# Rescheduling of the ranking, row fetches and first expert groups across the last attention slots and the epilogue

A Trainium2 kernel in raw Bass, reviewed for correctness before it was run.

## The reference

~~~python
import numpy as np
import jax
import jax.numpy as jnp
def _softmax(x, axis=-1):
    return jax.nn.softmax(x, axis=axis)
def _gelu(x):
    return jax.nn.gelu(x, approximate=True)
def _silu(x):
    return jax.nn.silu(x)
def _sigmoid(x):
    return jax.nn.sigmoid(x)
def _layernorm(x, axis=-1, eps=1e-05):
    m = jnp.mean(x, axis=axis, keepdims=True)
    v = jnp.var(x, axis=axis, keepdims=True)
    return (x - m) / jnp.sqrt(v + eps)
def _scatter_add(tgt, idx, src, axis=0):
    return tgt.at[idx].add(src)
def _segment_sum(src, seg, n):
    return jax.ops.segment_sum(src, seg, n)
kernel_name = 'mk_prb_d1_jaxref_r4_e89807'
def setup_inputs(seed: int=0):
    np.random.seed(seed)
    _w = jnp.asarray
    def _L0_attn_setup():
        import jax, jax.numpy as jnp
        import numpy as np
        B, T, D, H, R = (1, 1024, 256, 16, 64)
        HD = D // H
        STD = 0.02
        def _low_rank_proj(x, a, b):
            mid = jnp.einsum('btd,hdr->bhtr', x, a)
            return jnp.einsum('bhtr,hrd->bhtd', mid, b)
        key = jax.random.key(seed)
        ks = jax.random.split(key, 8)
        return {'hidden_states': jax.random.normal(ks[0], (B, T, D), jnp.float32), 'q_a': STD * jax.random.normal(ks[1], (H, D, R), jnp.float32), 'q_b': STD * jax.random.normal(ks[2], (H, R, HD), jnp.float32), 'k_a': STD * jax.random.normal(ks[3], (H, D, R), jnp.float32), 'k_b': STD * jax.random.normal(ks[4], (H, R, HD), jnp.float32), 'v_w': STD * jax.random.normal(ks[5], (D, D), jnp.float32), 'v_b': jnp.zeros((D,), jnp.float32), 'o_w': STD * jax.random.normal(ks[6], (D, D), jnp.float32), 'o_b': jnp.zeros((D,), jnp.float32)}
    _L0_attn_in = _L0_attn_setup()
    def _L0_ffn_setup():
        import jax, jax.numpy as jnp
        import numpy as np
        N_EXPERT_CAPACITY = 2
        key = jax.random.key(seed)
        k1, k2, k3, k4 = jax.random.split(key, 4)
        B, S, D, E, F = (8, 256, 256, 8, 512)
        x = jax.random.normal(k1, (B, S, D), dtype=jnp.float32)
        choice_w = jax.random.uniform(k2, (E, D), dtype=jnp.float32, minval=-1.0, maxval=1.0) * (1.0 / np.sqrt(D))
        w1 = jax.random.uniform(k3, (E, D, F), dtype=jnp.float32, minval=-1.0, maxval=1.0) * (1.0 / np.sqrt(D))
        w2 = jax.random.uniform(k4, (E, F, D), dtype=jnp.float32, minval=-1.0, maxval=1.0) * (1.0 / np.sqrt(F))
        return {'x': x, 'choice_w': choice_w, 'w1': w1, 'w2': w2}
    _L0_ffn_in = _L0_ffn_setup()
    _d = {'L0_attn_hidden_states': _L0_attn_in['hidden_states'], 'L0_attn_q_a': _L0_attn_in['q_a'], 'L0_attn_q_b': _L0_attn_in['q_b'], 'L0_attn_k_a': _L0_attn_in['k_a'], 'L0_attn_k_b': _L0_attn_in['k_b'], 'L0_attn_v_w': _L0_attn_in['v_w'], 'L0_attn_v_b': _L0_attn_in['v_b'], 'L0_attn_o_w': _L0_attn_in['o_w'], 'L0_attn_o_b': _L0_attn_in['o_b'], 'L0_ffn_choice_w': _L0_ffn_in['choice_w'], 'L0_ffn_w1': _L0_ffn_in['w1'], 'L0_ffn_w2': _L0_ffn_in['w2']}
    _x0 = _d['L0_attn_hidden_states']
    _d['L0_attn_hidden_states'] = jax.random.normal(jax.random.fold_in(jax.random.key(seed), 1), (16, 512, 256), dtype=_x0.dtype)
    del _x0
    return _d
def reference(L0_attn_hidden_states, L0_attn_q_a, L0_attn_q_b, L0_attn_k_a, L0_attn_k_b, L0_attn_v_w, L0_attn_v_b, L0_attn_o_w, L0_attn_o_b, L0_ffn_choice_w, L0_ffn_w1, L0_ffn_w2):
    def _L0_attn_ref(hidden_states, q_a, q_b, k_a, k_b, v_w, v_b, o_w, o_b):
        import jax, jax.numpy as jnp
        import numpy as np
        B, T, D, H, R = (1, 1024, 256, 16, 64)
        HD = D // H
        STD = 0.02
        def _low_rank_proj(x, a, b):
            mid = jnp.einsum('btd,hdr->bhtr', x, a)
            return jnp.einsum('bhtr,hrd->bhtd', mid, b)
        Bc, Tc, Dc = hidden_states.shape
        q = _low_rank_proj(hidden_states, q_a, q_b)
        k = _low_rank_proj(hidden_states, k_a, k_b)
        v = hidden_states @ v_w.T + v_b
        v = v.reshape(Bc, Tc, H, HD).transpose(0, 2, 1, 3)
        scale = 1.0 / np.sqrt(HD).astype(np.float32)
        att = jnp.einsum('bhtd,bhsd->bhts', q, k) * scale
        causal = jnp.tril(jnp.ones((Tc, Tc), dtype=bool))
        att = jnp.where(causal[None, None], att, jnp.finfo(att.dtype).min)
        att = jax.nn.softmax(att, axis=-1)
        y = jnp.einsum('bhts,bhsd->bhtd', att, v)
        y = y.transpose(0, 2, 1, 3).reshape(Bc, Tc, Dc)
        return y @ o_w.T + o_b
    def _L0_ffn_ref(x, choice_w, w1, w2):
        import jax, jax.numpy as jnp
        import numpy as np
        N_EXPERT_CAPACITY = 2
        B, S, D = x.shape
        E = choice_w.shape[0]
        k = S * N_EXPERT_CAPACITY // E
        probs = jax.nn.softmax(jnp.einsum('bsd,ed->bse', x, choice_w), axis=-1)
        G, I = jax.lax.top_k(jnp.swapaxes(probs, -1, -2), k)
        x_in = jnp.take_along_axis(x[:, None, :, :], I[..., None], axis=2)
        h = jax.nn.silu(jnp.einsum('bekd,edf->bekf', x_in, w1))
        x_mlp = jnp.einsum('bekf,efd->bekd', h, w2)
        b_idx = jnp.arange(B)[:, None, None]
        out = jnp.zeros_like(x).at[b_idx, I].add(G[..., None] * x_mlp)
        return out
    x = L0_attn_hidden_states
    xn = _layernorm(x, axis=-1)
    x = x + _L0_attn_ref(xn, L0_attn_q_a, L0_attn_q_b, L0_attn_k_a, L0_attn_k_b, L0_attn_v_w, L0_attn_v_b, L0_attn_o_w, L0_attn_o_b) + _L0_ffn_ref(xn, L0_ffn_choice_w, L0_ffn_w1, L0_ffn_w2)
    return x
_drawn_inputs = setup_inputs
def setup_inputs(seed=0):
    import zlib
    import numpy as np
    out = dict(_drawn_inputs(seed))
    spreads = {'L0_attn_v_b': (0.0, 0.292), 'L0_attn_o_b': (0.0, 0.1)}
    factors = {'L0_attn_q_a': 8.0,
     'L0_attn_q_b': 8.0,
     'L0_attn_k_a': 8.0,
     'L0_attn_k_b': 8.0,
     'L0_attn_v_w': 4.8}
    for name, (base, spread) in spreads.items():
        noise = np.random.default_rng([zlib.crc32(name.encode()), seed]).standard_normal(out[name].shape)
        drawn = base * np.exp(spread * noise) if base else spread * noise
        out[name] = jnp.asarray(drawn.astype(out[name].dtype))
    for name, factor in factors.items():
        out[name] = (out[name] * factor).astype(out[name].dtype)
    return out
~~~

## The kernel before

This version passed the check below.

Parts that the change does not touch are left out, as marked.

~~~python
import concourse.bass as bass
from concourse import mybir
from contextlib import ExitStack
B, T, D = 16, 512, 256
H, HD, R = 16, 16, 64
E, F = 8, 512
CAP = T * 2 // E
P = 128
TT, DT, FT = T // P, D // P, F // P
EPS = 1e-5
GH = 4
GB = H // GH
NG = B * GB
UN = 10
TERMS = ((0, 0), (0, 1), (1, 0), (0, 2), (2, 0), (1, 1))
KS = HD * len(TERMS)
SHIFT = 2
NEG = -1e30
GB4 = 4
EG = B // GB4
HB = B // 2
HALF = HB * E
PER_VISIT = HB // GB4
VISITS = 2 * E
PICKS = 8
SCALE = 1.0 / HD ** 0.5
# ... lines 27 to 35 left out
PROJECTIONS = (
# ... lines 37 to 40 left out
SUMS = (
# ... lines 42 to 45 left out
def slot_steps(b, g):
    G = GB * b + g
# ... lines 48 to 59 left out
            continue
        if 0 <= b + ahead < B and (kind, b + ahead) != ("mid", 1):
            put[t].append((kind, b + ahead, k))
    for t, step in routing_steps(G):
        put[t].append(step)
    out = []
    for t in range(UN):
        out += [("scoret", G + 1, t)] * (G + 1 < NG) + [("score", G + 3, t)] * (G + 3 < NG) + put[t]
    return out
RANK_OPS = 3 * (CAP // 8) - 1
RANK_PLACES = [2, 7]
RANK_FIRST = 29
FETCH_PLACES = (0, 2, 4, 6)
FETCH_FIRST = NG - PICKS - 1
RANK_ENDS = {61: (1, 2, 3, 4, 6, 7, 8, 9), 62: (1, 2, 3, 4, 6, 7, 8, 9), 63: (1, 2, 3, 4, 6, 7, 8, 9)}
RANK_LATE = 24
def routing_steps(G):
    out = []
    for half, gates in enumerate((27, NG - 7)):
        if G == gates:
            out += [(5, ("gate_max", half, 0)), (6, ("gate_max", half, 1)), (7, ("gate_exp", half, 0)),
                    (8, ("gate_norm", half, 0)), (9, ("gate_norm", half, 1))]
        if G == gates + 1:
            out += [(0, ("gate_norm", half, 2)), (2, ("rankt", half, 0))]
    if G == 28:
        out += [(3, ("first_row", 0, 0))]
    done = len(RANK_PLACES) * (G - RANK_FIRST)
    if 0 <= done < RANK_OPS:
        out += [(t, ("rank", done + m, 0)) for m, t in enumerate(RANK_PLACES) if done + m < RANK_OPS]
    if G == RANK_FIRST + RANK_OPS // len(RANK_PLACES) + 1:
        out += [(1, ("rows", 0, 0))]
    if G == RANK_FIRST + RANK_OPS // len(RANK_PLACES) + 2:
        out += [(2, ("rowst", 0, 0))]
    done = sum(len(places) for slot, places in RANK_ENDS.items() if slot < G)
    if G in RANK_ENDS:
        out += [(t, ("rank", done + m, 1)) for m, t in enumerate(RANK_ENDS[G])]
        assert sum(map(len, RANK_ENDS.values())) == RANK_LATE
    if NG - G == 5:
        out += [(0, ("w_load", 0, 0))]
    out += [(t, ("moe", step, 0)) for t, step in MOE_EARLY.get(G, ())]
    if 0 <= G - FETCH_FIRST < PICKS - 1:
        out += [(t, ("fetch", G - FETCH_FIRST, m)) for m, t in enumerate(FETCH_PLACES)]
    return out
def prologue_steps():
    foldt = lambda n: [("foldt", n, half) for half in range(2)]
    qk = lambda b, mt: [("qk_first", b, mt), ("qk", b, mt)]
    out = [("warm", 16, 0), ("xload", 0, 0)] + foldt(0) + [("lnstat", 0, 0), ("lnstat", 0, 1)]
    out += [("foldm", 0, 0), ("fold", 0, 0), ("warm", 8, 0)] + foldt(1) + [("lnapply", 0, 0), ("xload", 1, 0), ("warm", 8, 0)]
    out += foldt(2) + [("foldm", 1, 0), ("xt", 0, 0), ("xt", 0, 1), ("fold", 1, 0)] + foldt(3) + [("foldm", 2, 0), ("fold", 2, 0)]
    out += [("qk_first", 0, 0), ("foldm", 3, 0), ("qk", 0, 0), ("fold", 3, 0), ("mid", 0, 0), ("qk_first", 0, 2), ("qk_first", 0, 1)]
    out += [("qk", 0, 2), ("qk", 0, 1), ("mid", 0, 2)] + qk(0, 3) + [("wv", 0, 0), ("wv", 1, 0), ("warm", 10, 0)]
    out += [("stack", 0, 2), ("mid", 0, 1), ("mid", 0, 3), ("lnstat", 1, 0), ("lnstat", 1, 1), ("v", 0, 0), ("v", 0, 1)]
    out += [("wo", 0, 0), ("wo", 1, 0), ("v", 0, 2), ("v", 0, 3), ("lnapply", 1, 0)]
    for t in range(UN):
        out.append(("score", 0, t))
        out += {2: [("xt", 1, 0)], 4: [("xt", 1, 1)], 6: [("bias", 0, 0)], 7: qk(1, 0), 9: qk(1, 2)}.get(t, [])
    for t in range(UN):
        out += [("score", 1, t)] + [("maxt", 0, 0)] * (t == 2) + [("maxd", 0, 0)] * (t == 3)
        out += {1: [("mid", 1, 0)] + qk(1, 1), 4: [("mid", 1, 2)] + qk(1, 3), 6: [("mid", 1, 1)], 8: [("mid", 1, 3)]}.get(t, [])
    for t in range(UN):
        out += [("scoret", 0, t), ("score", 2, t)] + [("maxt", 1, 0)] * (t == 3) + [("maxd", 1, 0)] * (t == 4)
        out += [("ob", 0, 0)] * (t == 5)
    return out
MOE_EARLY = {
    61: ((3, ("w", 0, 0)), (6, ("w_low", 0, 0))),
    62: ((1, ("w", 0, 1)), (4, ("w_low", 0, 1)), (6, ("pick", 0, 0)), (7, ("pick", 0, 1))),
    63: ((0, ("h", 0, 0)), (0, ("h", 0, 1)), (1, ("h", 0, 2)), (8, ("h", 0, 3)))}
def epilogue_steps():
    moe = lambda steps: [("moe", step, 0) for step in steps]
    picks = [("pick", 1, dt) for dt in range(DT)]
    placed = {step for places in MOE_EARLY.values() for _, step in places} | set(picks)
    left = [s for body in range(E) for s in expert_steps(body) if s not in placed]
    return [("xadd", B - 1, 0), ("yt", B - 1, 0)] + [("fetch", PICKS - 1, j) for j in range(GB4)] \
        + [("gather", 0, 0), ("gather", 1, 0), ("yt", B - 1, 1)] + moe(picks) \
        + [("o", B - 1, tt) for tt in range(TT)] + moe(left)
def pair_steps(i):
    return [s for b in (2 * i, 2 * i + 1) for g in range(GB) for s in slot_steps(b, g)]
class Handover:
    def __init__(self, rows, gates, gate_sel, w_raw, picked, w_in, w_view, sel_done, gathered, out_stored,
                 ranked, top, top_row, top_at, first):
        self.rows = rows
        self.gates = gates
        self.gate_sel = gate_sel
        self.w_raw = w_raw
        self.picked = picked
        self.w_in = w_in
        self.w_view = w_view
# ... lines 147 to 173 left out
def build(nc, x, q_a, q_b, k_a, k_b, v_w, v_b, o_w, o_b, choice_w, w1, w2, out):
    fp32, f32r, bf16 = mybir.dt.float32, mybir.dt.float32r, mybir.dt.bfloat16
    i32, u32 = mybir.dt.int32, mybir.dt.uint32
    ALU, ACT, AX = mybir.AluOpType, mybir.ActivationFunctionType, mybir.AxisListType
    PAIRS = B // 2
# ... lines 179 to 189 left out
    S_PAIR = 16
# ... lines 191 to 193 left out
    xn_dram = nc.dram_tensor("xn_rows", (B * T, D), fp32, kind="Internal").ap()
    xn_v = xn_dram.rearrange("(b t p) d -> b p t d", b=B, p=P)
    ctx = ExitStack()
    with ctx:
        def sem(name):
            return ctx.enter_context(nc.semaphore(name))
        def keep(name, shape, dt):
            return ctx.enter_context(nc.sbuf_tensor(name, shape, dt))
# ... lines 202 to 227 left out
        banks = [ctx.enter_context(nc.psum_tensor(f"bank{i}", [P, 512], fp32)) for i in range(8)]
        with ExitStack() as mem:
            def sb(name, shape, dt):
                return mem.enter_context(nc.sbuf_tensor(name, shape, dt))
            first_life = ExitStack()
            def shared_room(name, shape, dt):
                return first_life.enter_context(nc.sbuf_tensor(name, shape, dt))
# ... lines 235 to 324 left out
            gate_exp = sem("gate_exp")
            first_step = sem("first_step")
            causal_done = sem("causal_done")
            ids = sem("ids")
            gate = sb("gate", [P, TT, HALF], fp32)
            gsum = sb("gsum", [P, TT, HB], fp32)
            first_i = [sb(f"first_i{u}", [P, 1], i32) for u in range(3)]
            GATED = 5
            SCORE, SCORET, Y, SHARED = banks[0:3], banks[3:5], banks[5], banks[6:8] + banks[3:6]
            attention = Attention(
                pv_ready, scoret_ready, score_done, exp_done, yraw_done, shared_done,
                filled_so_far[0:2])
            sp_moe, pool_moe, pool_end, act_moe, dve_moe, pe_moe = experts(
                nc, sem, ident, banks, moe, xn_dram, out_rows, room, attention)
            FIRST, PER_PAIR = UN * 3, UN * GB * 2
            def score_bank(u):
                return (u if u < FIRST else (u - FIRST) % PER_PAIR) % 3
            def score_back(u):
                return next(d for d in range(1, 6) if score_bank(u - d) == score_bank(u))
            N_CONST = 4
            STACK_DMAS = 16 * 4 * len(TERMS)
            N_WEIGHTS, N_OUT_WEIGHTS = 16 * 3, 16 * 2
            def program(eng, steps_fn):
                steps_fn(every, lambda value, per_pair: value)
            def bank_of(step):
# ... lines 350 to 365 left out
            @block.sync
            def _(sp):
                def first_factors(w, raw, dt):
                    sp.dma_start(fold_raw[w][:, dt, :, :], raw[:, P * dt:P * dt + P, :].rearrange("h p r -> p h r"))\
                        .then_inc(fold_a_in[DT * w + dt], 16)
                def ones():
                    sp.wait_ge(ones_done, 1)
                    for u in range(2):
                        sp.dma_start(kstk[u][KS:KS + SHIFT, :, :], ones_bf[:]).then_inc(ones_in, 16)
                def steps(todo, at):
                    for step in todo:
# ... lines 377 to 379 left out
                        elif kind == "xload":
                            if n >= 1:
                                sp.wait_ge(xn_done, at(n, 2))
                                sp.sem_inc(sp_past, 1)
                            if n == 0:
                                first_factors(0, q_a, 0)
                            sp.dma_start(xln[:], x_v[at(n, 2)]).then_inc(x_in, 16)
                            if n == 0:
                                first_factors(0, q_a, 1)
# ... lines 389 to 391 left out
                        elif kind == "lnapply":
                            sp.wait_ge(xn_done, at(n + 1, 2))
                            sp.sem_inc(sp_past, 1)
                            sp.dma_start(xn_v[at(n, 2)], xn[:]).then_inc(xn_stored, 16)
                        elif kind == "mid":
                            if n >= 2 and k < 2:
                                sp.wait_ge(scoret_ready, UN * (GB * (n - 2) + GB // 2 * (k + 1)))
                                sp.sem_inc(sp_past, 1)
                            sp.wait_ge(lo_done, at(GB * n + turn(k) + 1, 2 * GB))
                            side, m = divmod(k, 2)
                            stk = (qstk, kstk)[side][n % 2]
# ... lines 403 to 408 left out
                        elif kind == "xres":
                            if n >= 1:
                                sp.wait_ge(out_stored, at(16 * n, 32))
                                sp.sem_inc(sp_past, 1)
                            sp.dma_start(xres[:], x_v[at(n, 2)]).then_inc(xres_in, 16)
                        elif kind == "o" and k == TT - 1:
                            sp.wait_ge(shared_done[bank_of(step)], emptied(step, at))
                            sp.sem_inc(sp_past, 1)
                            sp.wait_ge(shared_done[bank_of(("o", n, TT - 2))], emptied(("o", n, TT - 2), at))
                            sp.sem_inc(sp_past, 1)
                            sp.dma_start(out_v[at(n, 2)], xres[:]).then_inc(out_stored, 16)
                        elif kind == "w_load":
                            sp.wait_ge(scoret_ready, UN * GB * (B - 1))
                            for w in range(2):
                                sp.dma_start(moe.w_raw[w], moe.w_view[w][0]).then_inc(moe.w_in[w], 16)
                program(sp, steps)
            @block.gpsimd
            def _(pool):
                nc.gpsimd.memset(ident[:], 0.0).then_inc(zeroed, 1)
                nc.gpsimd.memset(mhalf[:], -0.5).then_inc(consts, 1)
                nc.gpsimd.memset(eps[:], EPS).then_inc(consts, 1)
                pool.wait_ge(zeroed, 1)
                nc.gpsimd.affine_select(out=ident[:], in_=ident[:], compare_op=ALU.not_equal, fill=1.0, base=0,
                                        pattern=[[-1, P]], channel_multiplier=1).then_inc(ident_done, 1)
                nc.gpsimd.memset(ident_bf[:], 0.0).then_inc(zeroed, 1)
                nc.gpsimd.memset(rowmask[:], 0.0).then_inc(zeroed, 1)
                pool.wait_ge(zeroed, 3)
                nc.gpsimd.affine_select(out=ident_bf[:], in_=ident_bf[:], compare_op=ALU.not_equal, fill=1.0, base=0,
                                        pattern=[[-1, P]], channel_multiplier=1).then_inc(consts, 1)
# ... lines 438 to 440 left out
                def steps(todo, at):
                    for step in todo:
# ... lines 443 to 445 left out
                        elif kind == "fetch":
                            if k == 0:
                                if n == 0:
                                    last = ("xt", B - 1, DT - 1)
                                    pool.wait_ge(gate_step[0], GATED + RANK_OPS + 3)
                                    pool.wait_ge(xn_stored, 16 * B)
                                    pool.wait_ge(shared_ready[bank_of(last)], filled(last, at))
                                elif n == 1:
                                    pool.wait_ge(xn_done, B)
                                elif n in (2, 3):
                                    for last in (("v", B - 1, TT - 1), ("qk", B - 1, 3)):
                                        pool.wait_ge(shared_ready[bank_of(last)], filled(last, at))
                                elif n < PICKS - 1:
                                    for m in range(2):
                                        pool.wait_ge(stacked[(B - 1) % 2][m], landed_by(B - 1))
                                else:
                                    pool.wait_ge(scoret_ready, UN * GB * (B - 1))
                            gather(nc, moe, xn_dram, n, k)
                        elif kind == "lnstat" and k == 1:
                            pool.wait_ge(mv_done, at(n + 1, 2))
                            if n >= 1:
                                pool.wait_ge(xn_done, at(n, 2))
                            nc.gpsimd.tensor_tensor(vareps[:], meanvar[:, :, 1], eps[:], ALU.add).then_inc(vareps_done, 1)
                            pool.wait_ge(vareps_done, at(n + 1, 2))
                            nc.gpsimd.tensor_tensor(rstd[:], vareps[:], mhalf[:], ALU.pow).then_inc(rstd_done, 1)
                        elif kind == "mid":
                            pool.wait_ge(mid_done, at(GB * n + turn(k) + 1, 2 * GB))
                            if n >= 1:
                                pool.wait_ge(stacked[(n - 1) % 2][k % 2], landed_by(n - 1))
                            nc.gpsimd.tensor_tensor(qk_part[2][:, k, :], rest_of(n, k), qk_part[1][:, k, :],
                                                    ALU.subtract).then_inc(lo_done, 1)
                        elif kind == "scoret":
                            pool.wait_ge(exp_done, at(UN * n + k + 1, 8 * UN))
                            pool.sem_inc(pool_past1, 1)
                            cols = [col // P for _, _, col, _ in unit_parts(k, True)]
                            unit = probs[n % 2][:, 512 * k:512 * k + 512].rearrange("p (a c) -> p a c", c=P)
                            block = unit[:, 0:1, :] if len(cols) == 1 else unit[:, 0:cols[1] + 1:cols[1], :]
                            nc.gpsimd.affine_select(out=block, in_=block, compare_op=ALU.is_ge, fill=0.0, base=0,
                                                    pattern=[[0, len(cols)], [1, P]], channel_multiplier=-1)\
                                .then_inc(causal_done, 1)
                        elif kind == "xadd":
                            pool.wait_ge(xres_in, at(16 * (n + 1), 32))
                            if n == 0:
                                bias = ("ob", 0, 0)
                                pool.wait_ge(shared_done[bank_of(bias)], emptied(bias, at))
                            nc.gpsimd.tensor_tensor(xres[:], xres[:], ob_all[:].unsqueeze(1).to_broadcast([P, TT, D]),
                                                    ALU.add).then_inc(xres_done, 1)
                program(pool, steps)
                pool_end(pool)
            @block.scalar
            def _(act):
                act.wait_ge(foldb_zero, 1)
                def second_factors(w, raw):
                    for odd in range(2):
                        act.dma_start(foldb[R * odd:R * odd + R, w, :, HD * odd:HD * odd + HD],
                                      raw.rearrange("(c two) r j -> two r c j", two=2)[odd]).then_inc(fold_b_in[w], 16)
                second_factors(0, q_b)
                second_factors(1, k_b)
                def other_weights():
                    act.dma_start(vw_raw, v_w.rearrange("(t p) d -> p t d", p=P)).then_inc(weights_in, 16)
                    act.dma_start(choice_raw, choice_w).then_inc(weights_in, 16)
# ... lines 507 to 509 left out
                def steps(todo, at):
                    for step in todo:
# ... lines 512 to 519 left out
                        elif kind == "rankt":
                            act.wait_ge(shared_ready[p], filled(step, at))
                            if n == 1:
                                act.wait_ge(gate_step[0], GATED + RANK_OPS)
                            nc.scalar.activation(moe.ranked[0][:], src[0:HALF, :], ACT.Copy).then_inc(shared_done[p], 1)
                        elif kind == "foldt" and k == 0:
# ... lines 526 to 577 left out
                        elif kind == "stack":
                            act.wait_ge(lo_done, turn(k) + 1)
                            act.sem_inc(act_past, 1)
                            for t, term in enumerate(TERMS):
                                act.dma_start(kstk[0][t:KS:len(TERMS), 0:H // 2, :], qk_part[term[1]][:, k, :]).then_inc(stacked[0][0], 16)
                        elif kind == "scoret":
                            act.wait_ge(scoret_ready, at(UN * n + k + 1, 8 * UN))
# ... lines 585 to 593 left out
            def _(dve):
# ... lines 595 to 604 left out
                def steps(todo, at):
                    for step in todo:
# ... lines 607 to 639 left out
                        elif kind == "rank":
# ... lines 641 to 643 left out
                            dve.wait_ge(gate_step[k], GATED + n)
                            rank(nc, moe, n).then_inc(gate_step[k], 1)
                        elif kind == "rows":
                            dve.wait_ge(gate_step[0], GATED + RANK_OPS)
# ... lines 648 to 763 left out
            def _(pe):
# ... lines 765 to 783 left out
                def steps(todo, at):
                    for step in todo:
# ... lines 786 to 799 left out
                        elif kind == "rowst":
                            pe.wait_ge(gate_step[0], GATED + RANK_OPS + 2)
                            nc.tensor.transpose(dst[:, 0:HALF], moe.top_row[:], ident[0:HALF, 0:HALF])
                            nc.tensor.transpose(dst[:, HALF:2 * HALF], moe.top[:], ident[0:HALF, 0:HALF])\
# ... lines 804 to 812 left out
                        elif kind == "foldm":
                            if n % DT == 0:
                                pe.wait_ge(fold_b_in[n // DT], 16 * 2)
                            await_units(step, [("foldt", n, half) for half in range(2)], at)
                            for c in range(H // 2):
                                half, r = divmod(c, 4)
# ... lines 819 to 852 left out
                        elif kind == "qk_first":
                            await_units(step, [("xt", n, dt) for dt in range(DT if n >= 1 else 1)]
                                        + [("fold", DT * (k // 2), 0)] * (n == 0), at)
                            qk_passes(dst[:], k, 0)
# ... lines 857 to 899 left out
                        elif kind == "pv":
                            b, g = divmod(n, GB)
                            if k == 0:
# ... lines 903 to 906 left out
                                if g == 0:
                                    await_units(step, [("v", b, tt) for tt in range(TT)], at)
                                if n >= 1:
                                    pe.wait_ge(yraw_done, at(n, 8))
# ... lines 911 to 925 left out
                        elif kind == "yt":
                            await_units(step, [("ytr", GB * n + g, 0) for g in range(GB)], at)
                            for tt in range(TT):
                                last = nc.tensor.transpose(dst[:, P * tt:P * tt + P], ytok[:, tt, P * k:P * k + P], ident[:])
                            last.then_inc(shared_ready[p], 1)
                        elif kind == "o":
                            await_units(step, [("yt", n, dt) for dt in range(DT)]
                                        + [("wo", dt, 0) for dt in range(DT) if n == 0], at)
                            rows = slice(P * k, P * k + P)
                            three_passes(dst[:, 0:D], lambda dt: yt_hi[:, dt, rows], lambda dt: yt_lo[:, dt, rows],
                                         lambda dt: wo_hi[:, dt, :], lambda dt: wo_lo[:, dt, :]).then_inc(shared_ready[p], 1)
                program(pe, steps)
RANK_GROUPS = 6
def expert_steps(body):
    out = []
    for grp in range(EG):
        n = EG * body + grp
        v, second = divmod(n, PER_VISIT)
        if n == RANK_GROUPS:
            out.append(("rowst", 1, 0))
        out += [("h", n, ft) for ft in range(FT)]
        if second and v + 1 < VISITS:
            out += [("w", v + 1, 0), ("w_low", v + 1, 0)]
        if n + 1 < EG * E:
            out += [("pick", n + 1, dt) for dt in range(DT)]
        if n + PICKS < EG * E:
            out.append(("gather", n + PICKS, 0))
        if n + 2 < EG * E:
            out.append(("select", n + 2, 0))
        out += [("rank", n, 0)] * (n < RANK_GROUPS)
        for j in range(GB4 // 2):
            out += [("down", n - 1, j)] * (n >= 1) + [("rank", n, 1)] * (n < RANK_GROUPS and j == 0)
        if n == RANK_GROUPS - 1:
            out.append(("rows", 1, 0))
        if not second and v >= 1:
            out += [("w", v, 1), ("w_low", v, 1)]
    return out + [("down", n, j) for j in range(GB4 // 2) if body == E - 1]
def place_of(n):
    v, second = divmod(n, PER_VISIT)
    half, e = divmod(v, E)
    return HB * half + GB4 * second, e
def gather(nc, moe, xn_dram, n, j):
    first, e = place_of(n)
    nc.gpsimd.indirect_dma_start(
        out=moe.picked[n % PICKS][:, j, :], out_offset=None, in_=xn_dram,
        in_offset=bass.IndirectOffsetOnAxis(ap=moe.rows[:, first + j, e:e + 1], axis=0)).then_inc(moe.gathered[n % PICKS], 16)
def select(nc, moe, n):
    first, e = place_of(n)
    nc.vector.tensor_copy(moe.gate_sel[n % EG][:], moe.gates[:, first:first + GB4, e:e + 1]).then_inc(moe.sel_done, 1)
def rank(nc, moe, n):
    r, op = divmod(n, 3)
    a, z, eight = moe.ranked[r % 2], moe.ranked[(r + 1) % 2], slice(8 * r, 8 * r + 8)
# ... lines 978 to 981 left out
    return nc.vector.match_replace(z[:], moe.top[:, eight], a[:], -1.0)
def by_be(t, half):
    return t[:, HB * half:HB * half + HB, :].rearrange("p b e -> p (b e)")
def experts(nc, sem, ident, banks, moe, xn_dram, out_rows, room, attention):
    fp32, f32r = mybir.dt.float32, mybir.dt.float32r
    ALU, ACT = mybir.AluOpType, mybir.ActivationFunctionType
# ... lines 988 to 992 left out
    pt_hi, pt_lo = room.pt_hi, room.pt_lo
    hid, hid_hi, hid_lo, mixed = room.hid, room.hid_hi, room.hid_lo, room.mixed
    PICK, UP, DOWN = banks[0:2], banks[2:6], banks[6:8]
    w_in = moe.w_in
    w_high = [sem(f"w{w}_high") for w in (1, 2)]
    w_done = [sem(f"w{w}_done") for w in (1, 2)]
    pick_ready, pick_hi, pick_done = sem("pick_ready"), sem("pick_hi"), sem("pick_done")
    up_ready, silu_done, hid_high, hid_done = sem("up_ready"), sem("silu_done"), sem("hid_high"), sem("hid_done")
    down_ready, mixed_done = sem("down_ready"), sem("mixed_done")
    added = [sem(f"added{g}") for g in range(EG)]
    rank_step, rows_ready, rows_in, gates_in = sem("rank_step"), sem("rows_ready"), sem("rows_in"), sem("gates_in")
    def sp_step(sp, kind, n, k):
        if kind == "w" and n >= 1:
            sp.wait_ge(w_done[k], n)
            sp.dma_start(moe.w_raw[k], moe.w_view[k][n % E]).then_inc(w_in[k], 16)
    def pool_step(pool, kind, n, k):
        grp = n % EG
        if kind == "gather":
            if n == EG * E // 2:
                pool.wait_ge(rows_in, 1)
            pool.wait_ge(pick_ready, DT * (n - PICKS + 1))
            for j in range(GB4):
                gather(nc, moe, xn_dram, n, j)
        elif kind == "down":
            first, e = place_of(n)
            pool.wait_ge(mixed_done, GB4 // 2 * n + k + 1)
            if n == 0 and k == 0:
                pool.wait_ge(moe.out_stored, 16 * B)
            if n >= PER_VISIT and k == 0:
                before = n - PER_VISIT
                pool.wait_ge(added[before % EG], 16 * GB4 * (before // EG + 1))
            for j in (2 * k, 2 * k + 1):
                nc.gpsimd.indirect_dma_start(
                    out=out_rows,
                    out_offset=bass.IndirectOffsetOnAxis(ap=moe.rows[:, first + j, e:e + 1], axis=0),
                    in_=mixed[grp][:, j, :], in_offset=None, compute_op=ALU.add).then_inc(added[grp], 16)
    def pool_end(pool):
        for g in range(EG):
            pool.wait_ge(added[g], 16 * GB4 * E)
    def act_step(act, kind, n, k):
        if kind == "w":
            act.wait_ge(w_in[k], 16 * (n + 1))
            if k == 0 and n >= 1:
                act.wait_ge(up_ready, FT * PER_VISIT * n)
            elif n >= 1:
                act.wait_ge(down_ready, GB4 // 2 * PER_VISIT * n)
            nc.scalar.activation(w_hi[k][:], moe.w_raw[k], ACT.Copy).then_inc(w_high[k], 1)
        elif kind == "pick":
            act.wait_ge(pick_ready, DT * n + k + 1)
            nc.scalar.activation(pt_hi[:, k, :], PICK[k][:], ACT.Copy).then_inc(pick_hi, 1)
        elif kind == "h":
            act.wait_ge(up_ready, FT * n + k + 1)
            if FT * n + k >= 2:
                act.wait_ge(hid_done, FT * n + k - 1)
            nc.scalar.activation(hid[k % 2][:], UP[k][:], ACT.Silu).then_inc(silu_done, 1)
    def dve_step(dve, kind, n, k):
        grp = n % EG
        if kind == "w_low":
            dve.wait_ge(w_high[k], n + 1)
            nc.vector.tensor_tensor(w_lo[k][:], moe.w_raw[k], w_hi[k][:], ALU.subtract).then_inc(w_done[k], 1)
        elif kind == "select":
            if n == EG * E // 2:
                dve.wait_ge(gates_in, 1)
            select(nc, moe, n)
        elif kind == "rank":
            for m in (RANK_LATE + 4 * n + 2 * k, RANK_LATE + 4 * n + 2 * k + 1):
                if m < RANK_OPS:
                    if m > RANK_LATE:
                        dve.wait_ge(rank_step, m - RANK_LATE)
                    rank(nc, moe, m).then_inc(rank_step, 1)
        elif kind == "rows":
            dve.wait_ge(rank_step, RANK_OPS - RANK_LATE)
            nc.vector.tensor_copy(moe.top_row[:], moe.top_at[:]).then_inc(rank_step, 1)
            dve.wait_ge(rank_step, RANK_OPS - RANK_LATE + 1)
            nc.vector.tensor_scalar(moe.top_row[:], moe.top_row[:], moe.first[0:HALF, :], float(HB * T), ALU.add,
                                    ALU.add).then_inc(rank_step, 1)
        elif kind == "rowst":
            dve.wait_ge(rows_ready, 1)
            nc.vector.tensor_copy(by_be(moe.rows, 1), PICK[0][:, 0:HALF]).then_inc(rows_in, 1)
            nc.vector.tensor_copy(by_be(moe.gates, 1), PICK[0][:, HALF:2 * HALF]).then_inc(gates_in, 1)
        elif kind == "pick":
            dve.wait_ge(pick_hi, DT * n + k + 1)
            if n == 0 and k == 0:
                dve.wait_ge(attention.pv_ready, NG - GB)
            nc.vector.tensor_tensor(pt_lo[:, k, :], PICK[k][:], pt_hi[:, k, :], ALU.subtract).then_inc(pick_done, 1)
        elif kind == "h":
            u = FT * n + k
            dve.wait_ge(silu_done, u + 1)
            if n == 0 and k == 0:
                dve.wait_ge(attention.pv_ready, NG - 1)
            if n == 1 and k == 0:
                dve.wait_ge(attention.scoret_ready, UN * NG)
            nc.vector.tensor_copy(hid_hi[n % 2][:, k, :], hid[k % 2][:]).then_inc(hid_high, 1)
            dve.wait_ge(hid_high, u + 1)
            nc.vector.tensor_tensor(hid_lo[n % 2][:, k, :], hid[k % 2][:], hid_hi[n % 2][:, k, :], ALU.subtract).then_inc(hid_done, 1)
        elif kind == "down":
# ... lines 1089 to 1091 left out
            if n == 0 and k == 0:
                dve.wait_ge(attention.scoret_ready, UN * NG)
            if n >= EG and k == 0:
                dve.wait_ge(added[grp], 16 * GB4 * (n // EG))
            for t in range(2):
                j = 2 * k + t
                last = nc.vector.tensor_scalar(mixed[grp][:, j, :], DOWN[k][:, D * t:D * t + D],
                                               gate_sel[grp][:, j, :], None, ALU.mult)
            last.then_inc(mixed_done, 1)
    def pe_step(pe, kind, n, k):
        if kind == "rowst":
            pe.wait_ge(rank_step, RANK_OPS - RANK_LATE + 2)
            pe.wait_ge(pick_done, DT * RANK_GROUPS + 1)
            nc.tensor.transpose(PICK[0][:, 0:HALF], moe.top_row[:], ident[0:HALF, 0:HALF])
            nc.tensor.transpose(PICK[0][:, HALF:2 * HALF], moe.top[:], ident[0:HALF, 0:HALF])\
                .then_inc(rows_ready, 1)
        elif kind == "pick":
            if k == 0:
                pe.wait_ge(gathered[n % PICKS], 16 * GB4 * (n // PICKS + 1))
                if n == 0:
                    pe.wait_ge(attention.score_done, UN * NG)
            if n >= 1:
                pe.wait_ge(pick_done, DT * (n - 1) + k + 1)
            if n == RANK_GROUPS + 1 and k == 0:
                pe.wait_ge(gates_in, 1)
            for j in range(GB4):
                last = nc.tensor.transpose(PICK[k][:, P * j:P * j + P], picked[n % PICKS][:, j, P * k:P * k + P], ident[:])
            last.then_inc(pick_ready, 1)
        elif kind == "h":
            u = FT * n + k
# ... lines 1122 to 1125 left out
            if n >= 1:
                pe.wait_ge(silu_done, u - FT + 1)
            elif k == 1:
                pe.wait_ge(attention.exp_done, UN * NG)
            elif k == FT - 1:
                pe.wait_ge(attention.yraw_done, NG)
            f = slice(P * k, P * k + P)
            passes = ((w1_hi, pt_hi), (w1_hi, pt_lo), (w1_lo, pt_hi))
            for m, (a, b) in enumerate(passes):
                if k == 0 and m == 2 and n % PER_VISIT == 0:
                    pe.wait_ge(w_done[0], n // PER_VISIT + 1)
                for dt in range(DT):
                    last = nc.tensor.matmul(UP[k][:], a[:, dt, f], b[:, dt, :],
                                            start=m == 0 and dt == 0, stop=m == 2 and dt == DT - 1)
            last.then_inc(up_ready, 1)
        elif kind == "down":
            u = GB4 // 2 * n + k
            if k == 0:
                pe.wait_ge(hid_done, FT * (n + 1))
                if n % PER_VISIT == 0:
                    pe.wait_ge(w_done[1], n // PER_VISIT + 1)
            if n >= 1:
                pe.wait_ge(mixed_done, u - 1)
            else:
                pe.wait_ge(attention.shared_done[k], attention.shared_units[k])
            for t in range(2):
                r = slice(P * (2 * k + t), P * (2 * k + t) + P)
                todo_mm = [(a[:, ft, r], b[:, ft, :]) for ft in range(FT)
                           for a, b in ((hid_hi[n % 2], w2_hi), (hid_hi[n % 2], w2_lo), (hid_lo[n % 2], w2_hi))]
                for m, (a, b) in enumerate(todo_mm):
                    last = nc.tensor.matmul(DOWN[k][:, D * t:D * t + D], a, b, start=m == 0, stop=m == len(todo_mm) - 1)
            last.then_inc(down_ready, 1)
    return sp_step, pool_step, pool_end, act_step, dve_step, pe_step
_INS = ["L0_attn_hidden_states", "L0_attn_q_a", "L0_attn_q_b", "L0_attn_k_a", "L0_attn_k_b", "L0_attn_v_w",
        "L0_attn_v_b", "L0_attn_o_w", "L0_attn_o_b", "L0_ffn_choice_w", "L0_ffn_w1", "L0_ffn_w2"]
def kernel(**inputs):
    import numpy as np
    import concourse.bacc as bacc
    from concourse.bass_utils import run_bass_kernel_spmd
    nc = bacc.Bacc("TRN2", target_bir_lowering=False, num_devices=1)
    arrays, args = {}, []
    for name in _INS:
        a = np.ascontiguousarray(inputs[name])
        arrays[f"in_{name}"] = a
        args.append(nc.dram_tensor(f"in_{name}", a.shape, mybir.dt.from_np(a.dtype), kind="ExternalInput").ap())
    out = nc.dram_tensor("out_rows", (B, T, D), mybir.dt.float32, kind="ExternalOutput").ap()
# ... lines 1172 to 1175 left out
~~~

## The change

The change starts ranking the second half's gates as soon as its transposed copy exists. Seventeen ranking operations are spread over slots 58 to 63, and the other thirty run three per expert group. Row fetches are spaced out around the gate work, the first expert group's picks and weights start earlier, and the second group's picks and hidden-layer matmuls and the second expert's weight loads are pulled into slot 63 and between the last output projections. Gathers for the second half use a lead of five groups because their row numbers now arrive later, and the final wait for the scattered results moves from the gpsimd queue to the sync queue.

~~~diff
--- before.py
+++ after.py
@@ -68,12 +68,11 @@
     return out
 RANK_OPS = 3 * (CAP // 8) - 1
 RANK_PLACES = [2, 7]
 RANK_FIRST = 29
-FETCH_PLACES = (0, 2, 4, 6)
-FETCH_FIRST = NG - PICKS - 1
-RANK_ENDS = {61: (1, 2, 3, 4, 6, 7, 8, 9), 62: (1, 2, 3, 4, 6, 7, 8, 9), 63: (1, 2, 3, 4, 6, 7, 8, 9)}
-RANK_LATE = 24
+FETCHES = {55: (0, 2, 4, 6), 56: (0, 2, 4, 6), 57: (0, 2, 4, 6), 59: (0, 2, 4, 6), 60: (0, 2, 4, 6), 61: (0, 2, 4, 6), 62: (0, 2, 4, 6)}
+RANK_ENDS = {58: (8,), 59: (4, 8), 60: (4, 8), 61: (1, 3, 5, 7, 9), 62: (1, 3, 5, 7, 9), 63: (3, 5)}
+RANK_LATE = 17
 def routing_steps(G):
     out = []
     for half, gates in enumerate((27, NG - 7)):
         if G == gates:
@@ -96,10 +95,10 @@
         assert sum(map(len, RANK_ENDS.values())) == RANK_LATE
     if NG - G == 5:
         out += [(0, ("w_load", 0, 0))]
     out += [(t, ("moe", step, 0)) for t, step in MOE_EARLY.get(G, ())]
-    if 0 <= G - FETCH_FIRST < PICKS - 1:
-        out += [(t, ("fetch", G - FETCH_FIRST, m)) for m, t in enumerate(FETCH_PLACES)]
+    if G in FETCHES:
+        out += [(t, ("fetch", list(FETCHES).index(G), m)) for m, t in enumerate(FETCHES[G])]
     return out
 def prologue_steps():
     foldt = lambda n: [("foldt", n, half) for half in range(2)]
     qk = lambda b, mt: [("qk_first", b, mt), ("qk", b, mt)]
@@ -120,19 +119,18 @@
         out += [("scoret", 0, t), ("score", 2, t)] + [("maxt", 1, 0)] * (t == 3) + [("maxd", 1, 0)] * (t == 4)
         out += [("ob", 0, 0)] * (t == 5)
     return out
 MOE_EARLY = {
-    61: ((3, ("w", 0, 0)), (6, ("w_low", 0, 0))),
-    62: ((1, ("w", 0, 1)), (4, ("w_low", 0, 1)), (6, ("pick", 0, 0)), (7, ("pick", 0, 1))),
-    63: ((0, ("h", 0, 0)), (0, ("h", 0, 1)), (1, ("h", 0, 2)), (8, ("h", 0, 3)))}
+    61: ((1, ("w", 0, 0)), (3, ("w_low", 0, 0)), (8, ("pick", 0, 0)), (9, ("pick", 0, 1))),
+    62: ((1, ("w", 0, 1)), (4, ("w_low", 0, 1))),
+    63: ((0, ("w_early", 1, 0)), (0, ("w_early", 1, 1)), (0, ("h", 0, 0)), (0, ("h", 0, 1)), (5, ("h", 0, 2)), (9, ("h", 0, 3)), (6, ("pick", 1, 0)), (7, ("pick", 1, 1)))}
 def epilogue_steps():
     moe = lambda steps: [("moe", step, 0) for step in steps]
-    picks = [("pick", 1, dt) for dt in range(DT)]
-    placed = {step for places in MOE_EARLY.values() for _, step in places} | set(picks)
+    placed = {step for places in MOE_EARLY.values() for _, step in places} | set([("gather", FETCHED, 0)] + [("h", 1, ft) for ft in range(FT)])
     left = [s for body in range(E) for s in expert_steps(body) if s not in placed]
-    return [("xadd", B - 1, 0), ("yt", B - 1, 0)] + [("fetch", PICKS - 1, j) for j in range(GB4)] \
-        + [("gather", 0, 0), ("gather", 1, 0), ("yt", B - 1, 1)] + moe(picks) \
-        + [("o", B - 1, tt) for tt in range(TT)] + moe(left)
+    return [("yt", B - 1, 0), ("gather", 0, 0), ("gather", 1, 0), ("yt", B - 1, 1), ("moe", ("h", 1, 0), 0), ("xadd", B - 1, 0)] \
+        + [("o", B - 1, 0), ("moe", ("h", 1, 1), 0), ("o", B - 1, 1), ("moe", ("h", 1, 2), 0), ("o", B - 1, 2)] \
+        + [("moe", ("h", 1, 3), 0), ("o", B - 1, 3)] + [("moe", ("gather", FETCHED, 0), 0)] + moe(left)
 def pair_steps(i):
     return [s for b in (2 * i, 2 * i + 1) for g in range(GB) for s in slot_steps(b, g)]
 class Handover:
     def __init__(self, rows, gates, gate_sel, w_raw, picked, w_in, w_view, sel_done, gathered, out_stored,
@@ -333,9 +331,9 @@
             SCORE, SCORET, Y, SHARED = banks[0:3], banks[3:5], banks[5], banks[6:8] + banks[3:6]
             attention = Attention(
                 pv_ready, scoret_ready, score_done, exp_done, yraw_done, shared_done,
                 filled_so_far[0:2])
-            sp_moe, pool_moe, pool_end, act_moe, dve_moe, pe_moe = experts(
+            sp_moe, pool_moe, results_landed, act_moe, dve_moe, pe_moe = experts(
                 nc, sem, ident, banks, moe, xn_dram, out_rows, room, attention)
             FIRST, PER_PAIR = UN * 3, UN * GB * 2
             def score_bank(u):
                 return (u if u < FIRST else (u - FIRST) % PER_PAIR) % 3
@@ -421,8 +419,9 @@
                             sp.wait_ge(scoret_ready, UN * GB * (B - 1))
                             for w in range(2):
                                 sp.dma_start(moe.w_raw[w], moe.w_view[w][0]).then_inc(moe.w_in[w], 16)
                 program(sp, steps)
+                results_landed(sp)
             @block.gpsimd
             def _(pool):
                 nc.gpsimd.memset(ident[:], 0.0).then_inc(zeroed, 1)
                 nc.gpsimd.memset(mhalf[:], -0.5).then_inc(consts, 1)
@@ -490,9 +489,8 @@
                                 pool.wait_ge(shared_done[bank_of(bias)], emptied(bias, at))
                             nc.gpsimd.tensor_tensor(xres[:], xres[:], ob_all[:].unsqueeze(1).to_broadcast([P, TT, D]),
                                                     ALU.add).then_inc(xres_done, 1)
                 program(pool, steps)
-                pool_end(pool)
             @block.scalar
             def _(act):
                 act.wait_ge(foldb_zero, 1)
                 def second_factors(w, raw):
@@ -934,9 +932,11 @@
                             rows = slice(P * k, P * k + P)
                             three_passes(dst[:, 0:D], lambda dt: yt_hi[:, dt, rows], lambda dt: yt_lo[:, dt, rows],
                                          lambda dt: wo_hi[:, dt, :], lambda dt: wo_lo[:, dt, :]).then_inc(shared_ready[p], 1)
                 program(pe, steps)
-RANK_GROUPS = 6
+RANK_GROUPS = 11
+AHEAD = (8, 5)
+FETCHED = len(FETCHES)
 def expert_steps(body):
     out = []
     for grp in range(EG):
         n = EG * body + grp
@@ -947,17 +947,15 @@
         if second and v + 1 < VISITS:
             out += [("w", v + 1, 0), ("w_low", v + 1, 0)]
         if n + 1 < EG * E:
             out += [("pick", n + 1, dt) for dt in range(DT)]
-        if n + PICKS < EG * E:
-            out.append(("gather", n + PICKS, 0))
+        out += [("gather", n + lead, 0) for half, lead in enumerate(AHEAD)
+                if FETCHED <= n + lead < EG * E and (n + lead) // (VISITS // 2 * PER_VISIT) == half]
         if n + 2 < EG * E:
             out.append(("select", n + 2, 0))
-        out += [("rank", n, 0)] * (n < RANK_GROUPS)
+        out += [("rank", n, 0)] * (n < RANK_GROUPS - 1) + [("rows", 1, 0)] * (n == RANK_GROUPS - 1)
         for j in range(GB4 // 2):
-            out += [("down", n - 1, j)] * (n >= 1) + [("rank", n, 1)] * (n < RANK_GROUPS and j == 0)
-        if n == RANK_GROUPS - 1:
-            out.append(("rows", 1, 0))
+            out += [("down", n - 1, j)] * (n >= 1) + [("rank", n, j + 1)] * (n < RANK_GROUPS - 1)
         if not second and v >= 1:
             out += [("w", v, 1), ("w_low", v, 1)]
     return out + [("down", n, j) for j in range(GB4 // 2) if body == E - 1]
 def place_of(n):
@@ -1001,17 +999,18 @@
     down_ready, mixed_done = sem("down_ready"), sem("mixed_done")
     added = [sem(f"added{g}") for g in range(EG)]
     rank_step, rows_ready, rows_in, gates_in = sem("rank_step"), sem("rows_ready"), sem("rows_in"), sem("gates_in")
     def sp_step(sp, kind, n, k):
-        if kind == "w" and n >= 1:
+        if kind == ("w" if n >= 2 else "w_early") and n >= 1:
             sp.wait_ge(w_done[k], n)
             sp.dma_start(moe.w_raw[k], moe.w_view[k][n % E]).then_inc(w_in[k], 16)
     def pool_step(pool, kind, n, k):
         grp = n % EG
         if kind == "gather":
             if n == EG * E // 2:
                 pool.wait_ge(rows_in, 1)
-            pool.wait_ge(pick_ready, DT * (n - PICKS + 1))
+            if n >= PICKS:
+                pool.wait_ge(pick_ready, DT * (n - PICKS + 1))
             for j in range(GB4):
                 gather(nc, moe, xn_dram, n, j)
         elif kind == "down":
             first, e = place_of(n)
@@ -1025,11 +1024,11 @@
                 nc.gpsimd.indirect_dma_start(
                     out=out_rows,
                     out_offset=bass.IndirectOffsetOnAxis(ap=moe.rows[:, first + j, e:e + 1], axis=0),
                     in_=mixed[grp][:, j, :], in_offset=None, compute_op=ALU.add).then_inc(added[grp], 16)
-    def pool_end(pool):
+    def results_landed(sp):
         for g in range(EG):
-            pool.wait_ge(added[g], 16 * GB4 * E)
+            sp.wait_ge(added[g], 16 * GB4 * E)
     def act_step(act, kind, n, k):
         if kind == "w":
             act.wait_ge(w_in[k], 16 * (n + 1))
             if k == 0 and n >= 1:
@@ -1054,13 +1053,13 @@
             if n == EG * E // 2:
                 dve.wait_ge(gates_in, 1)
             select(nc, moe, n)
         elif kind == "rank":
-            for m in (RANK_LATE + 4 * n + 2 * k, RANK_LATE + 4 * n + 2 * k + 1):
-                if m < RANK_OPS:
-                    if m > RANK_LATE:
-                        dve.wait_ge(rank_step, m - RANK_LATE)
-                    rank(nc, moe, m).then_inc(rank_step, 1)
+            m = RANK_LATE + 3 * n + k
+            if m < RANK_OPS:
+                if m > RANK_LATE:
+                    dve.wait_ge(rank_step, m - RANK_LATE)
+                rank(nc, moe, m).then_inc(rank_step, 1)
         elif kind == "rows":
             dve.wait_ge(rank_step, RANK_OPS - RANK_LATE)
             nc.vector.tensor_copy(moe.top_row[:], moe.top_at[:]).then_inc(rank_step, 1)
             dve.wait_ge(rank_step, RANK_OPS - RANK_LATE + 1)
@@ -1154,9 +1153,9 @@
                            for a, b in ((hid_hi[n % 2], w2_hi), (hid_hi[n % 2], w2_lo), (hid_lo[n % 2], w2_hi))]
                 for m, (a, b) in enumerate(todo_mm):
                     last = nc.tensor.matmul(DOWN[k][:, D * t:D * t + D], a, b, start=m == 0, stop=m == len(todo_mm) - 1)
             last.then_inc(down_ready, 1)
-    return sp_step, pool_step, pool_end, act_step, dve_step, pe_step
+    return sp_step, pool_step, results_landed, act_step, dve_step, pe_step
 _INS = ["L0_attn_hidden_states", "L0_attn_q_a", "L0_attn_q_b", "L0_attn_k_a", "L0_attn_k_b", "L0_attn_v_w",
         "L0_attn_v_b", "L0_attn_o_w", "L0_attn_o_b", "L0_ffn_choice_w", "L0_ffn_w1", "L0_ffn_w2"]
 def kernel(**inputs):
     import numpy as np
~~~

## The check

The check is the build for the chip, then a run in the instruction-level simulator with its race detector on. The run must end, and the outputs must be finite and agree with the reference within bounds. The ways it can end:

A. it passes
B. a data race: two accesses to the same memory (SBUF, PSUM or DRAM) that nothing orders, a PSUM bank conflict among them
C. a semaphore race: a wait that different increments can meet, or an increment or clear that is not ordered with a wait and can change what the wait sees
D. deadlock or hang: instructions wait on each other for ever, whether the build finds the cycle, the simulator stops, or the run times out
E. NaN or inf turns up in an output or on the way
F. wrong values: finite, but they differ from the reference by more than the check allows
G. a read of memory that was never written or still holds another tile's data, or an access out of bounds
H. the build refuses the kernel: no space, an operand or instruction that the hardware rules do not allow, or a check of the builder such as low-precision accumulation
I. the chip stops the program with an error

## The review, before the run

**Ranking counts.** `RANK_ENDS` holds 1+2+2+5+5+2 = 17 places, which matches `RANK_LATE`. The expert part runs `m = RANK_LATE + 3 * n + k` for n = 0..9 and k = 0..2, so 17..46, which is exactly `RANK_OPS` = 47.

- Operation 17 is a `match_replace` and waits on nothing. Its inputs come from operations 14 and 15, which operation 16 already waited for through `GATED + n`.
- `rows` waits for 30 and raises `rank_step` to 32. The PE `rowst` waits for 32 and for `pick_done` 23, which is pick(11, 0). Pick(12, 0) then waits for `gates_in`. These agree with `RANK_GROUPS` = 11.
- The rank at slot 58, place 8, follows `rankt` at place 2. The first half's reads of `moe.top` precede `rankt` in PE order.

**Gathers.** Fetches cover n = 0..6, the epilogue adds 7, lead 8 gives 8..15 and lead 5 gives 16..31. Each appears once. Gather 16 sits in group 11 behind `rowst`, so `rows_in` cannot block for ever. Gather 7 loses its explicit `scoret_ready` wait. By then the gpsimd queue has waited for `exp_done` of 640, and each exp waited for its `scoret_ready`, so the order still holds.

**Weights.** `w_early` for n = 1 waits for `w_done[k]` ≥ 1 before it reloads `w_raw[k]`. The ordinary `w` step skips n = 1 on the sync queue, so each load happens once. `w_in` reaches 32 only after the first use.

**Final wait.** Each `added[g]` gets 8 × 4 × 16 = 512, which `results_landed` awaits on the sync queue.

**PSUM.** Pick(0) in slot 61 still waits for all 640 `score_done`, and the last score is issued in slot 60. Pick(1) waits for `pick_done` 1 and 2 before it reuses its banks. The h(1, k) steps use banks 2 to 5, separate from the output projections in banks 6 and 7.

**`pt_hi` and `pt_lo`: the least trusted place.** Both have a single buffer. ACT writes `pt_hi[:, k, :]` after waiting only for `pick_ready`, and DVE writes `pt_lo[:, k, :]` after `pick_hi`. Neither write waits for the previous group's hidden-layer matmuls.

What protected those reads was PE program order. All four h(n, ft) stood before pick(n+1), so `pick_ready` of the next pick implied that the reads had finished. The Trainium skill's TensorE page says matmuls complete in program order, so that implicit guard was sound in the old schedule, where h(0, 3) stood at place 8 of slot 63 and pick(1) in the epilogue.

`slot_steps` emits the places in ascending t. The new slot 63 therefore issues:
- t = 0: h(0, 0) and h(0, 1)
- t = 5: h(0, 2)
- t = 6 and 7: pick(1, 0) and pick(1, 1)
- t = 9: h(0, 3)

PE raises `pick_ready` to 3 and 4, and ACT may then overwrite both halves of `pt_hi` while DVE overwrites `pt_lo`. Afterwards PE issues h(0, 3), whose `passes` read `pt_hi` and `pt_lo` for both dt. For n = 0 and k = 3 its visible own wait is `attention.yraw_done` ≥ 64, which names neither `pick_hi` nor `pick_done`.

The overwriting cannot be held back until h(0, 3) has read, because no pick step waits for `up_ready`. Nothing visible orders the ACT and DVE writes against that read.

The one doubt is the position of the last `yraw` copy, which is not shown. If it ran on DVE after pick(1, 1), the wait would order the writes before the read. The last quarter of group 0's hidden units would then be computed from group 1's tokens, with no race and wrong values. If it runs earlier or on ACT, at least some of the writes are unordered with the read. Neither case is correct.

**Deadlock.** ACT and DVE reach pick(1) with all producers earlier in order. H(1, k) needs `silu_done` 1..4, which come from group 0. No cycle was found.

A 3%, B 75%, C 1%, D 3%, E 1%, F 15%, G 1%, H 1%, I 0%.

Forecast: B.

## The result

The version failed with a data race.

~~~text
RaceCondition: Single-core race (core 0)
WRITE(pt_hi) without proper synchronization with prior op READ(pt_hi) which is PE instruction #4947, but this WRITE is only synchronized with PE instructions through #4934.
Prior Instruction I-20114 :  PE Matmult out=[dt.float32@bank5_set:[[512, 128], [1, 512]]] in=[dt.float32r@pt_hi_set:[[1024, 128], [1, 512]], dt.float32r@w1_lo_set+384:[[1024, 128], [1, 128]]] start_tensor_calc=False stop_tensor_calc=False tile_size=(128, 128) tile_position=(0, 0) 
Current Instruction I-6516 : ACT Activation wait:S[pick_ready]>=3 out=[dt.float32r@pt_hi_set:[[1024, 128], [1, 512]]] in=[dt.float32@bank0_set:[[512, 128], [1, 512]], 0, 1, 0] func=ActivationFunctionType.Copy  update:S[pick_hi]++1
~~~

## The repair

A later version passed the same check. Against the failing version:

~~~diff
--- before.py
+++ after.py
@@ -116,19 +116,19 @@
         out += [("score", 1, t)] + [("maxt", 0, 0)] * (t == 2) + [("maxd", 0, 0)] * (t == 3)
         out += {1: [("mid", 1, 0)] + qk(1, 1), 4: [("mid", 1, 2)] + qk(1, 3), 6: [("mid", 1, 1)], 8: [("mid", 1, 3)]}.get(t, [])
     for t in range(UN):
         out += [("scoret", 0, t), ("score", 2, t)] + [("maxt", 1, 0)] * (t == 3) + [("maxd", 1, 0)] * (t == 4)
         out += [("ob", 0, 0)] * (t == 5)
     return out
 MOE_EARLY = {
     61: ((1, ("w", 0, 0)), (3, ("w_low", 0, 0)), (8, ("pick", 0, 0)), (9, ("pick", 0, 1))),
     62: ((1, ("w", 0, 1)), (4, ("w_low", 0, 1))),
-    63: ((0, ("w_early", 1, 0)), (0, ("w_early", 1, 1)), (0, ("h", 0, 0)), (0, ("h", 0, 1)), (5, ("h", 0, 2)), (9, ("h", 0, 3)), (6, ("pick", 1, 0)), (7, ("pick", 1, 1)))}
+    63: ((0, ("w_early", 1, 0)), (0, ("w_early", 1, 1)), (0, ("h", 0, 0)), (0, ("h", 0, 1)), (6, ("h", 0, 2)), (8, ("h", 0, 3)), (9, ("pick", 1, 0)), (9, ("pick", 1, 1)))}
 def epilogue_steps():
     moe = lambda steps: [("moe", step, 0) for step in steps]
     placed = {step for places in MOE_EARLY.values() for _, step in places} | set([("gather", FETCHED, 0)] + [("h", 1, ft) for ft in range(FT)])
     left = [s for body in range(E) for s in expert_steps(body) if s not in placed]
     return [("yt", B - 1, 0), ("gather", 0, 0), ("gather", 1, 0), ("yt", B - 1, 1), ("moe", ("h", 1, 0), 0), ("xadd", B - 1, 0)] \
         + [("o", B - 1, 0), ("moe", ("h", 1, 1), 0), ("o", B - 1, 1), ("moe", ("h", 1, 2), 0), ("o", B - 1, 2)] \
         + [("moe", ("h", 1, 3), 0), ("o", B - 1, 3)] + [("moe", ("gather", FETCHED, 0), 0)] + moe(left)
 def pair_steps(i):
     return [s for b in (2 * i, 2 * i + 1) for g in range(GB) for s in slot_steps(b, g)]
~~~

## Why

**The fault.** `pt_hi` and `pt_lo` have one buffer each for all expert groups. In `act_step`, a pick writes `pt_hi[:, k, :]` after `act.wait_ge(pick_ready, DT * n + k + 1)` only. Nothing there waits for the previous group's up matmuls to finish reading. What kept this safe was the order of the PE program: every `("h", n, ft)` stood before `("pick", n + 1, dt)`. A raised `pick_ready` therefore also meant that the earlier matmuls were done. The Trainium skill's TensorE page says that matmuls complete in program order.

The new line for slot 63 breaks that order. `slot_steps` emits places by ascending t, so PE issues:
- h(0, 0) and h(0, 1) at 0,
- h(0, 2) at 5,
- pick(1, 0) at 6 and pick(1, 1) at 7,
- h(0, 3) at 9.

**Matching the message.**
- The write waits for `S[pick_ready]>=3`. That is 2·1 + 0 + 1, so it is ACT's copy for pick(1, 0), from bank 0 into half 0 of `pt_hi`.
- The read writes `bank5`, which is `UP[3]`, and takes `w1_lo_set+384`, which is 128·3. So k = 3.
- Pairing `w1_lo` with `pt_hi` is the third pass. Half 0 means dt = 0, which agrees with both start and stop being False.
- No later group's h(n, 3) can precede this write, so the read belongs to h(0, 3).

The semaphore covers PE only through #4934, while the read is #4947. It was issued after the transposes whose completion raised `pick_ready` to 3. The tool names the READ as the prior operation, so in that run the read came ahead of the write. The order was luck of timing.

**The repair.** It changes only the slot 63 line. The two picks move from 6 and 7 to 9, and h(0, 3) moves from 9 to 8. All four h(0, ·) now precede pick(1, 0) in PE order, so `pick_ready` ≥ 3 again implies that their reads are finished. DVE's `pt_lo` write follows through `pick_hi`, and half 1 follows through `pick_ready` ≥ 4. This is a real ordering through a semaphore on a later PE instruction, so it cures the race and does not merely silence the check.

Moving h(0, 2) from 5 to 6 has nothing to do with it, since that step already stood before the picks. Moving the picks to 9 alone would also have restored that order by reading, because h(0, 3) is listed before them in the tuple and `put[t].append(step)` keeps that order (not run). The rank, fetch, gather, `w_early` and final-wait changes stay as they were in the version that passed.

**Not settled.** The tool reported one pair. The same hazard on `pt_lo` and on half 1 follows from the code but was not reported. What fills the rest of the gap between #4934 and #4947 cannot be counted, because other steps of that slot are left out.

## On a chip

It would be a real hazard on a chip: the overview page of the Trainium skill says the engines run in parallel and that unsynchronised access to the same memory is a genuine danger. If ACT ran ahead of h(0, 3), the last quarter of group 0's hidden units would be computed wholly or partly from group 1's tokens, and no printed line of the kernel checks for that. Whether chip timing would bring that about is shown by nothing here; in the simulated run the read came first.

## The review in hindsight

The forecast and the cause were both right. The deciding step was asking what protected the single-buffered `pt_hi` before the change. The review found that "What protected those reads was PE program order", and then listed slot 63 by place, which put both picks ahead of h(0, 3). The tool named one of the pairs this gives: ACT's copy for pick(1, 0) and h(0, 3)'s read.

The review left one doubt: that `yraw_done` might order the writes before the read, giving wrong values without a race. The message closes it for the reported write, since the read is the prior operation there. The lines that place the last `yraw` copy were left out, so keeping some weight on F was fair.

One link could have been stated more fully. "no pick step waits for `up_ready`" says nothing about other waits earlier in ACT's queue. ACT's own h(0, 3) step, which does wait for `up_ready` ≥ 4, is placed at 9 and so comes after the picks in that queue. That would have answered for the printed ACT steps; ACT's other steps in that slot are left out.

## What to carry to other kernels

When steps are moved earlier in a schedule, list for each single-buffered tile the waits of its next writer, and ask which of its readers they cover. A semaphore raised by a later matmul or transpose on PE also covers earlier matmuls only because matmuls complete in program order; moving the raising instruction in front of a reader removes that cover without changing any wait line. Write out the new issue order per engine and, for readers on PE, check that the last one still stands before the PE instruction whose increment releases the writer.
